# A change to a kernel

A Trainium2 kernel in raw Bass for eight cores. Each change is traced through the code before it is run; then its result is given, and at the end why.

## The inputs

From the reference program:

~~~python
kernel_name = 'mk_xattn_seq_d4_seqx_r4_b9c2e9'
~~~

The reference program's inputs, by name, type and shape, before any split over the cores:

~~~text
x: float32 [8, 256, 256]
ctx_768: float32 [8, 77, 192]
mask_BxS2_if1: int32 [8, 77]
L0_xattn_ln1_g: float32 [256]
L0_xattn_ln1_b: float32 [256]
L0_xattn_ln2_g: float32 [256]
L0_xattn_ln2_b: float32 [256]
L0_xattn_ln3_g: float32 [256]
L0_xattn_ln3_b: float32 [256]
L0_xattn_sa_wq: float32 [256, 1024]
L0_xattn_sa_wk: float32 [256, 1024]
L0_xattn_sa_wv: float32 [256, 1024]
L0_xattn_sa_wo: float32 [1024, 256]
L0_xattn_sa_bo: float32 [256]
L0_xattn_ca_wq: float32 [256, 1024]
L0_xattn_ca_wk: float32 [192, 1024]
L0_xattn_ca_wv: float32 [192, 1024]
L0_xattn_ca_wo: float32 [1024, 256]
L0_xattn_ca_bo: float32 [256]
L0_xattn_ff_w1: float32 [256, 2048]
L0_xattn_ff_b1: float32 [2048]
L0_xattn_ff_w2: float32 [1024, 256]
L0_xattn_ff_b2: float32 [256]
L1_xattn_wq1: float32 [1024, 256]
L1_xattn_wk1: float32 [1024, 256]
L1_xattn_wv1: float32 [1024, 256]
L1_xattn_wo1: float32 [256, 1024]
L1_xattn_bo1: float32 [256]
L1_xattn_wq2: float32 [1024, 256]
L1_xattn_wk2: float32 [1024, 192]
L1_xattn_wv2: float32 [1024, 192]
L1_xattn_wo2: float32 [256, 1024]
L1_xattn_bo2: float32 [256]
L1_xattn_w_geglu: float32 [2048, 256]
L1_xattn_b_geglu: float32 [2048]
L1_xattn_w_ffout: float32 [256, 1024]
L1_xattn_b_ffout: float32 [256]
L1_xattn_ln1_g: float32 [256]
L1_xattn_ln1_b: float32 [256]
L1_xattn_ln2_g: float32 [256]
L1_xattn_ln2_b: float32 [256]
L1_xattn_ln3_g: float32 [256]
L1_xattn_ln3_b: float32 [256]
L2_xattn_Wq: float32 [256, 2048]
L2_xattn_Wk: float32 [192, 2048]
L2_xattn_Wv: float32 [192, 2048]
L2_xattn_Wo: float32 [2048, 256]
L2_xattn_gamma: float32 [256]
L2_xattn_beta: float32 [256]
L3_xattn_ln1_g: float32 [256]
L3_xattn_ln1_b: float32 [256]
L3_xattn_ln2_g: float32 [256]
L3_xattn_ln2_b: float32 [256]
L3_xattn_ln3_g: float32 [256]
L3_xattn_ln3_b: float32 [256]
L3_xattn_Wq1: float32 [256, 1024]
L3_xattn_Wk1: float32 [256, 1024]
L3_xattn_Wv1: float32 [256, 1024]
L3_xattn_Wo1: float32 [1024, 256]
L3_xattn_bo1: float32 [256]
L3_xattn_Wq2: float32 [256, 1024]
L3_xattn_Wk2: float32 [192, 1024]
L3_xattn_Wv2: float32 [192, 1024]
L3_xattn_Wo2: float32 [1024, 256]
L3_xattn_bo2: float32 [256]
L3_xattn_Wff1: float32 [256, 2048]
L3_xattn_bff1: float32 [2048]
L3_xattn_Wff2: float32 [1024, 256]
L3_xattn_bff2: float32 [256]
~~~

## The kernel

This version passes the check below. Parts that the changes do not touch are left out, as marked.

~~~python
import numpy as np
import concourse.bass as bass
from concourse import mybir
F32 = mybir.dt.float32
F32R = mybir.dt.float32r
I32 = mybir.dt.int32
ALU = mybir.AluOpType
ACT = mybir.ActivationFunctionType
AX = mybir.AxisListType
P = 128
NCORES = 8
SEQ, DM = 256, 256
NKEY, DCTX = 77, 192
KEYP = NKEY + 1
HEADS, DH = 16, 64
DATT = HEADS * DH
SCALE = DH ** -0.5
PAIRS = HEADS // 2
DFF = 4 * DM
FFT = DFF // P
MHEADS, MDH = 8, 256
MPAIRS = MHEADS // 2
MSCALE = MDH ** -0.5
JT = SEQ // P
KT = DM // P
CROWS, CT = 96, DCTX // 96
CHUNK = 1024
NSLOT = 12
NSTAGE = 5
NWHOLE = 6
EPS = 1e-5
MASKED = 2.0 ** 127
BLOCKS = 3
PHASES = [("self", 0), ("cross", 0), ("ff", 0), ("self", 1), ("cross", 1), ("ff", 1), ("masked", 0),
# ... lines 35 to 41 stand in the diff
CHUNKS_OF = {
    "self": ["QK0", "V0", "QK1", "V1", "O0", "QK2", "QK3", "O1"],
    "cross": ["Q0", "O0", "Q1", "O1"],
    "ff": ["GA0", "GA1", "D0", "GA2", "GA3", "D1"],
    "masked": [],
}
CONTEXT = ["K0", "V0", "K1", "V1"]
SPLIT_NAMES = [(_g, _n) for _g, (_kind, _) in enumerate(PHASES) for _n in CHUNKS_OF[_kind]]
WHOLE_NAMES = []
for _g in (1, 2, 4, 5):
    if PHASES[_g][0] == "cross":
        WHOLE_NAMES += [(_g, _n) for _n in CONTEXT]
    WHOLE_NAMES += [(_g, f"{FOLD_NAMES[FOLD_AFTER[_g]]}{_u}") for _u in range(MPAIRS)]
WHOLE_NAMES += [(EARLY_CONTEXT, _n) for _n in CONTEXT]
WHOLE_AFTER = {11: 1, 12: 1, 13: 1, 14: 1, 15: 1, 16: 1, 20: 1, 22: 2, 23: 1, 25: 1, 26: 3, 31: 4, 39: 3, 40: 1, 44: 3, 48: 3}
STREAM = []
for _n, _name in enumerate(SPLIT_NAMES):
    STREAM.append(_name)
    _done = sum(WHOLE_AFTER[_k] for _k in WHOLE_AFTER if _k < _n)
    STREAM += WHOLE_NAMES[_done:_done + WHOLE_AFTER.get(_n, 0)]
# ... lines 62 to 70 left out
def rows_of(i):
    g, name = STREAM[i]
    return CROWS if name[:2] in ("MK", "MV") or (PHASES[g][0] == "cross" and name[0] in "KV") else P
def build(nc, x_in, w_in, ctx_in, mask_in, ln_in, ffb_in, bias_in, mln_in, out):
# ... lines 75 to 80 left out
    X = sb("X", [P, JT, DM])
# ... lines 82 to 84 left out
    lnT = sb("lnT", [P, 2, BLOCKS * 3, KT])
    ffb = sb("ffb", [P, BLOCKS, 2 * FFT])
    bias = sb("bias", [P, 2, DM])
    mln = sb("mln", [P, 2, DM])
# ... lines 89 to 92 left out
    xhat = sb("xhat", [P, JT, DM])
    xT = xhat[:, :, :].rearrange("p j d -> p (j d)").rearrange("p (k t) -> p k t", k=KT)
    hTh, hTl = sb("hTh", [P, KT, SEQ], F32R), sb("hTl", [P, KT, SEQ], F32R)
    kT = sb("kT", [P, PAIRS, 2, KEYP])
    foldT, mkT = sb("foldT", [P, 2 * MHEADS, KEYP]), sb("mkT", [P, 2 * MHEADS, KEYP])
    W32 = sb("W32", [P, NWHOLE, CHUNK])
    qkh, qkl = sb("qkh", [P, 2, 512], F32R), sb("qkl", [P, 2, 512], F32R)
    qkT = sb("qkT", [P, 2, 512])
    V = sb("V", [P, JT, HEADS, DH])
    mv_ = V[0:KEYP, :, :, :].rearrange("p j i d -> p (j i d)")
    Vc = sb("Vc", [NKEY, HEADS, DH])
    prob = sb("prob", [P, 2, 512])
    negmax = sb("negmax", [P, 2, 4])
    probT = sb("probT", [P, 2, 512])
    sums, rsum = sb("sums", [P, 2, 4]), sb("rsum", [P, 2, 4])
    oTh, oTl = sb("oTh", [P, 2, SEQ], F32R), sb("oTl", [P, 2, SEQ], F32R)
    ctx = sb("ctx", [CROWS, CT, KEYP])
    maskint = sb("maskint", [1, NKEY], I32)
    mask32 = sb("mask32", [1, 2, KEYP])
    maskrow = sb("maskrow", [1, 2, KEYP], F32R)
    ones32, ones = sb("ones32", [1, P]), sb("ones", [1, P], F32R)
    warm = sb("warm", [P, 2])
    bankS = [ps("S0"), ps("S1")]
# ... lines 116 to 121 stand in the diff
                "last": [bankO, bankQ, bankT[0], bankA]}
    valuebank = [bankT[0], bankT[1], bankO, bankA]
    gatebank, upbank = [bankT[0], bankT[1], bankQ], [bankS[0], bankS[1], bankM]
    maskedbank = [bankM, bankT[1]]
    keybank = [bankQ, bankO]
    qkbank = [bankQ, bankM]
    x_loaded = [sem("x_loaded0"), sem("x_loaded1")]
    ln_loaded, ctx_loaded, ffb_loaded, mask_loaded, mln_loaded = [
        sem(n) for n in ("ln_loaded", "ctx_loaded", "ffb_loaded", "mask_loaded", "mln_loaded")]
    consts_made, mask_ready, warm_made = sem("consts_made"), sem("mask_ready"), sem("warm_made")
    keys_zeroed, eps_made = sem("keys_zeroed"), sem("eps_made")
    stage_loaded = [sem(f"stage_loaded{i}") for i in range(NSTAGE)]
    first_half_loaded = sem("first_half_loaded")
    scalar_high, vector_split, pool_split = sem("scalar_high"), sem("vector_split"), sem("pool_split")
    pool_high = sem("pool_high")
    bias_loaded = [sem("bias_loaded0"), sem("bias_loaded1")]
    ctx_padded = sem("ctx_padded")
    whole_loaded = [sem(f"whole_loaded{i}") for i in range(NWHOLE)]
    xT_by_act, xT_by_dve = sem("xT_by_act"), sem("xT_by_dve")
    stored = sem("stored")
    x_done, xb_done = sem("x_done"), sem("xb_done")
# ... lines 143 to 147 left out
    fold_ready, fold_done = sem("fold_ready"), sem("fold_done")
    S = {}
    for kind, names in {
        "self": "qk_ready qk_high qk_split v_ready v_by_act v_by_dve s_ready max_ready exp_done sum_inv p_norm "
                "pT_ready pT_by_act pT_by_dve o_ready o_high o_split o_step",
        "cross": "k_ready k_copied v_ready v_copied q_ready q_copied s_ready "
                 "max_ready exp_done sum_inv p_norm pT_ready pT_copied o_ready o_high o_split o_step",
        "ff": "a_ready g_ready gelu_done f_ready f_high f_split f_step",
        "masked": "s_ready max_ready exp_done sum_inv p_norm pT_ready pT_copied o_step r_ready y_ready",
    }.items():
        S[kind] = {n: sem(f"{kind}_{n}") for n in names.split()}
    went_on = {nc.gpsimd.engine: sem("pool_went_on"), nc.vector.engine: sem("dve_went_on")}
    def after(eng, semaphore, count):
        if count > 0:
            eng.wait_ge(semaphore, count)
    def hold(eng, semaphore, count):
        eng.wait_ge(semaphore, count)
        eng.sem_inc(went_on[eng.engine], 1)
    def norms(g):
        return sum(PHASES[i][0] != "masked" for i in range(g + 1))
    def released(i):
        g, name = STREAM[i]
        kind, blk = PHASES[g]
        s, n = S[kind], int(name[-1])
        if name[0] == "M":
            return fold_ready, MPAIRS * FOLD_AFTER[g] + n + 1
# ... lines 174 to 176 left out
        if kind == "cross":
            return {"Q": (s["q_ready"], PAIRS * blk + 4 * n + 4), "K": (s["k_ready"], 2 * blk + n + 1),
                    "V": (s["v_ready"], 2 * blk + n + 1), "O": (s["o_step"], PAIRS * blk + 4 * n + 4)}[name[0]]
        return {"G": (s["a_ready"], FFT * blk + 2 * n + 2), "D": (s["f_step"], FFT * blk + 4 * n + 4)}[name[0]]
# ... lines 181 to 184 left out
    def low(i):
# ... lines 186 to 192 left out
    def arrive(pe, g, name):
        i = INDEX[g, name]
        if i in WHOLE:
            pe.wait_ge(whole_loaded[NTH[i] % NWHOLE], 16 * (NTH[i] // NWHOLE + 1))
        else:
            pe.wait_ge(*split_of(i))
    def w_tile(g, name, lo, n):
        i = INDEX[g, name]
        return high(i)[:, lo:lo + n], low(i)[:, lo:lo + n]
# ... lines 202 to 207 left out
    def product_early(pe, terms, late, high_there, low_there, starts=(0,), between=lambda: None):
        low_passes = []
        for n, (o, lhs, rhs, _) in enumerate(terms):
            if n < len(high_there):
                pe.wait_ge(*high_there[n])
            nc.tensor.matmul(o, lhs[0], rhs[0], start=(n in starts), stop=False, skip_group_check=True)
            nc.tensor.matmul(o, *((lhs[1], rhs[0]) if late else (lhs[0], rhs[1])), start=False, stop=False,
                             skip_group_check=True)
        between()
        for n, (o, lhs, rhs, last) in enumerate(terms):
            if n < len(low_there):
                pe.wait_ge(*low_there[n])
            low_passes.append(nc.tensor.matmul(o, *((lhs[0], rhs[1]) if late else (lhs[1], rhs[0])), start=False,
                                               stop=last, skip_group_check=True))
        return low_passes
    hT = [(hTh[:, k, :], hTl[:, k, :]) for k in range(KT)]
    def hT_there(g):
        return [[(hTh_by_act, norms(g)), (hTh_by_dve, norms(g))],
                [(hT_ready, KT * (norms(g) - 1) + k + 1) for k in range(KT)]]
    def hT_tokens(j):
        return [(hTh[:, k, j * P:(j + 1) * P], hTl[:, k, j * P:(j + 1) * P]) for k in range(KT)]
    def turnbank(g):
        return {"self": (bankM, bankS[1]), "cross": (bankT[0], bankT[1]), "ff": (bankM, bankQ),
                "masked": (bankM, bankT[1])}[PHASES[g][0]]
    def pe_turn_x(pe, g):
        masked = PHASES[g][0] == "masked"
        for _ in range(IDLE_PRODUCTS.get(g, 0)):
            nc.tensor.matmul(bankM[:, 0:P], ident[:, :], ident[:, :], start=True, stop=True)
        source = X if masked else xhat
        for k in range(KT):
            for j in range(JT):
                if k == 0:
                    if masked:
# ... lines 241 to 248 stand in the diff
                    t.then_inc(xT_ready, 1)
    def weigh_pair(pe, s, p, bank, heads, keys, values, there, at=0):
        for k, v in enumerate(values):
            for hh in range(2):
                if k == 0 and hh < len(there):
                    pe.wait_ge(*there[hh])
                m = nc.tensor.matmul(bank[hh * DH:(hh + 1) * DH, at:at + SEQ], v[:, 2 * p + hh, :],
                                     probT[0:keys, heads[hh][0], heads[hh][1] + k * SEQ:heads[hh][1] + (k + 1) * SEQ],
                                     start=(k == 0), stop=(k == len(values) - 1), skip_group_check=True)
        m.then_inc(s["o_ready"], 1)
    def o_project(pe, s, g, r, p):
        if p % 4 == 0:
            arrive(pe, g, f"O{p // 4}")
        if p == 0:
            after(pe, x_done, JT * g)
        rhs = w_tile(g, f"O{p // 4}", (p % 4) * DM, DM)
        terms = [(accum[:, j, :], [o[:, p % 2, j * P:(j + 1) * P] for o in (oTh, oTl)], rhs, p == PAIRS - 1)
                 for j in range(JT)]
        product_early(pe, terms, 0, [(s["o_high"], PAIRS * r + p + 1)], [(s["o_split"], PAIRS * r + p + 1)],
                      starts=(0,) if p == 0 else ())[-1].then_inc(s["o_step"], 1)
    def pairbank(g, p):
        return bankO if (g, p) == (0, 1) else bankQ
    def pe_self(pe, g):
        s, r = S["self"], PHASES[g][1]
        def qk(p):
            if p % 2 == 0 and INDEX[g, f"QK{p // 2}"] != BY_SCALAR[0]:
                arrive(pe, g, f"QK{p // 2}")
            if p > 0:
                pe.wait_ge(s["qk_split"], PAIRS * r + p)
            if p == 0:
                after(pe, fold_done, folded_before(g) - 1)
                if g + 1 == EARLY_CONTEXT:
                    pe.wait_ge(S["cross"]["k_copied"], 2 * r + 1)
            terms = [(bankQ[:, half * SEQ:(half + 1) * SEQ],
                      w_tile(g, f"QK{p // 2}", half * 512 + k * 256 + (p % 2) * P, P), hT[k], k == KT - 1)
                     for k in range(KT) for half in range(2)]
            there = [[signal for signal in part for half in range(2)] for part in hT_there(g)] if p == 0 else ((), ())
            product_early(pe, terms, 1, *there)[-1].then_inc(s["qk_ready"], 1)
        def first_pairs():
            def term(p, half, k, q, h, **kw):
                return nc.tensor.matmul(pairbank(g, p)[:, half * SEQ:(half + 1) * SEQ],
                                        w_tile(g, "QK0", half * 512 + k * 256 + p * P, P)[q], hT[k][h],
                                        skip_group_check=True, **kw)
            high_there, low_there = hT_there(g)
            for half in range(2):
                pe.wait_ge(scalar_high, half + 1)
                for k in range(KT):
                    if half == 0:
                        pe.wait_ge(*high_there[k])
                    for p in range(2):
                        term(p, half, k, 0, 0, start=(half == 0 and k == 0), stop=False)
            for k in range(KT):
                pe.wait_ge(*low_there[k])
                for p in range(2):
                    for half in range(2):
                        term(p, half, k, 0, 1, start=False, stop=False)
            for half in range(2):
                pe.wait_ge(vector_split, half + 1)
                for p in range(2):
                    for k in range(KT):
                        m = term(p, half, k, 1, 0, start=False, stop=(k == KT - 1))
                    if half == 1:
# ... lines 311 to 316 stand in the diff
                pe.wait_ge(scalar_high, 2 * BY_SCALAR.index(INDEX[g, f"V{half}"]) + 2)
                if n == 2:
                    pe.wait_ge(s["qk_split"], 2)
                w = [w_tile(g, f"V{half}", k * 512, 512) for k in range(KT)]
                for m, (h, q) in enumerate(((0, 0), (1, 0), (0, 1))):
                    for j in range(JT):
                        for k in range(KT):
                            if m == 2 and j == 0 and k == 0:
                                arrive(pe, g, f"V{half}")
                            v = nc.tensor.matmul(valuebank[n + j][:, :], hT_tokens(j)[k][h], w[k][q],
                                                 start=(m == 0 and k == 0), stop=(m == 2 and k == KT - 1),
                                                 skip_group_check=True)
                        if m == 2:
                            v.then_inc(s["v_ready"], 1)
                return
            if j == 0:
                arrive(pe, g, f"V{half}")
            if n == 2 and g + 1 == EARLY_CONTEXT:
                pe.wait_ge(S["cross"]["k_copied"], 2 * r + 2)
            if n == 3:
                after(pe, fold_done, folded_before(g))
            for k in range(KT):
                m = product(valuebank[n][:, :], hT_tokens(j)[k], w_tile(g, f"V{half}", k * 512, 512),
                            start=(k == 0), stop=(k == KT - 1))
            m.then_inc(s["v_ready"], 1)
        def scores(p):
            pe.wait_ge(s["qk_high"], PAIRS * r + p + 1)
            if p == 0:
                after(pe, fold_done, folded_before(g))
                if g + 1 == EARLY_CONTEXT:
                    pe.wait_ge(S["cross"]["v_copied"], 2 * r + 2)
# ... lines 348 to 351 left out
            for n, (q, k) in enumerate(((qkh, qkh), (qkl, qkh), (qkh, qkl))):
# ... lines 353 to 360 left out
        def turn(h):
# ... lines 362 to 366 left out
            for k in range(JT):
                for j in range(JT):
                    t = nc.tensor.transpose(bankT[h % 2][:, k * SEQ + j * P:k * SEQ + (j + 1) * P],
# ... lines 370 to 372 left out
        def weigh(p):
            after(pe, s["o_split"], PAIRS * r + p)
# ... lines 375 to 377 left out
            there = [(s[n], PAIRS * r + p + 1) for n in ("pT_by_act", "pT_by_dve")]
            weigh_pair(pe, s, p, bankO, [(0, 0), (1, 0)], P, [V[:, j, :, :] for j in range(JT)], there)
        if g == 0:
            first_pairs()
        else:
            qk(0)
        values(0)
        values(1)
        scores(0)
        if g > 0:
            qk(1)
        values(2)
        values(3)
        for p in range(PAIRS):
            if p + 1 < PAIRS:
                scores(p + 1)
            turn(2 * p)
            if p == PAIRS - 1:
                o_project(pe, s, g, r, PAIRS - 3)
            turn(2 * p + 1)
            if p + 2 < PAIRS:
# ... lines 399 to 406 stand in the diff
        o_project(pe, s, g, r, PAIRS - 1)
        if g + 1 != EARLY_CONTEXT:
            cross_values(pe, g + 1, 0, (1, 2, 3))
            cross_keys(pe, g + 1, 1)
        if g + 1 in FOLD_AFTER:
            fold_unit(pe, g + 1, 0, (0,))
        pe_turn_x(pe, g + 1)
        if g + 1 in FOLD_AFTER:
            fold_unit(pe, g + 1, 0, (1,))
    def cross_keys(pe, g, half):
        s, r = S["cross"], PHASES[g][1]
        arrive(pe, g, f"K{half}")
        if r == 0 and half == 0:
            pe.wait_ge(ctx_loaded, 16)
            pe.wait_ge(ctx_padded, 1)
        for i in range(4):
            for c in range(CT):
                m = nc.tensor.matmul(keybank[half][:, i * KEYP:(i + 1) * KEYP],
                                     whole_tile(g, f"K{half}", c * 512 + i * P, P), ctx[:, c, :],
# ... lines 426 to 432 stand in the diff
            arrive(pe, g, f"V{half}")
        for q in quarters:
            n, c = q // CT * SEQ, q % CT
            m = nc.tensor.matmul(cross_valuebank(g, half)[0:NKEY, n:n + SEQ], ctx[:, c, 0:NKEY],
                                 whole_tile(g, f"V{half}", c * 512 + n, SEQ), start=(c == 0), stop=(c == CT - 1))
        if 3 in quarters:
            m.then_inc(s["v_ready"], 1)
    def pe_cross(pe, g):
        s, r = S["cross"], PHASES[g][1]
        def query(p):
            if p % 4 == 0:
                arrive(pe, g, f"Q{p // 4}")
# ... lines 445 to 452 stand in the diff
            if p >= 2:
                pe.wait_ge(s["p_norm"], PAIRS * r + p - 1)
            if p == 0 and g in FOLD_AFTER:
                pe.wait_ge(fold_done, folded_before(g) + 1)
            if p == 1:
                pe.wait_ge(s["v_copied"], 2 * r + 1)
            u = p % 2
            pe.wait_ge(s["q_copied"], PAIRS * r + p + 1)
            for j in range(JT):
                m = nc.tensor.matmul(bankS[u][:, j * 2 * KEYP:(j + 1) * 2 * KEYP], qkT[:, u, j * P:(j + 1) * P],
                                     kT[:, p, :, :].rearrange("p e c -> p (e c)"), start=True, stop=True)
            m.then_inc(s["s_ready"], 1)
        def turn(p):
            pe.wait_ge(s["p_norm"], PAIRS * r + p + 1)
            if p >= 2:
                pe.wait_ge(s["pT_copied"], PAIRS * r + p - 1)
            turn_quad(p % 2, bankT[p % 2]).then_inc(s["pT_ready"], 1)
        def weigh(p):
            after(pe, s["o_split"], PAIRS * r + p - p % 2)
            if p == 0:
                pe.wait_ge(s["v_copied"], 2 * r + 2)
# ... lines 474 to 481 stand in the diff
        if g != EARLY_CONTEXT:
            pe.wait_ge(x_done, JT * g)
            cross_values(pe, g, 1)
        query(3)
        for a in range(0, PAIRS, 2):
            for p in (a, a + 1):
                if p + 2 < PAIRS:
                    scores(p + 2)
                turn(p)
            for p in (a, a + 1):
                if p + 4 < PAIRS:
                    query(p + 4)
            last = a + 2 == PAIRS
            for p in (a, a + 1):
                if p >= 2:
                    o_project(pe, s, g, r, p - 2)
                if last:
                    weigh(p)
            for p in (a, a + 1):
                if not last:
                    weigh(p)
        o_project(pe, s, g, r, PAIRS - 2)
        o_project(pe, s, g, r, PAIRS - 1)
        pe_fold(pe, g)
    def query_bank(p):
        return qkbank[p % 2][:, 0:SEQ]
# ... lines 508 to 513 left out
    def folded_before(g):
        return MPAIRS * sum(i < g for i in FOLD_AFTER)
    def fold_bank(g, u):
        return foldbank["last" if g + 1 == MASKED_PHASE else PHASES[g][0]][u]
    def fold_unit(pe, g, u, parts=(0, 1)):
        stage_ = FOLD_AFTER[g]
        name = f"{FOLD_NAMES[stage_]}{u}"
        if 0 in parts:
            arrive(pe, g, name)
        bank = fold_bank(g, u)
        if bank is bankA:
            pe.wait_ge(x_done, JT * (g + 1))
        if stage_ > 0 and stage_ != 2:
            pe.wait_ge(fold_done, MPAIRS * (stage_ - 1) + u + 1)
# ... lines 528 to 534 left out
        elif stage_ == 1:
            for k in range(KT):
                for hh in range(2):
                    i = 2 * k + hh
                    for d in range(2):
                        m = nc.tensor.matmul(bank[:, i * KEYP:(i + 1) * KEYP],
                                             whole_tile(g, name, (2 * hh + d) * DM + k * P, P),
                                             foldT[:, 4 * u + 2 * hh + d, :], start=(d == 0), stop=(d == 1))
        else:
            for hh in range(2):
                for d in range(2):
                    m = nc.tensor.matmul(bank[0:KEYP, hh * DM:(hh + 1) * DM], foldT[:, 4 * u + 2 * hh + d, :],
                                         whole_tile(g, name, (2 * hh + d) * DM, DM), start=(d == 0), stop=(d == 1))
        if 1 in parts:
            m.then_inc(fold_ready, 1)
    def pe_fold(pe, g):
        ahead = MPAIRS - 2 if g + 1 == MASKED_PHASE else MPAIRS - 1
# ... lines 552 to 554 left out
        if g + 1 < len(PHASES):
            pe_turn_x(pe, g + 1)
        if g in FOLD_AFTER:
            for u in range(ahead, MPAIRS):
                fold_unit(pe, g, u)
    def pe_ff(pe, g):
        s, r = S["ff"], PHASES[g][1]
        def up(i):
            if i % 2 == 0:
                arrive(pe, g, f"GA{i // 2}")
            after(pe, s["f_split"], FFT * r + i - 2)
            if i < 2:
                after(pe, fold_done, folded_before(g) - 1 + i)
            terms = [(bank[i % 3][:, 0:SEQ], w_tile(g, f"GA{i // 2}", half * 512 + k * 256 + (i % 2) * P, P), hT[k],
                      k == KT - 1) for half, bank in enumerate((gatebank, upbank)) for k in range(KT)]
            if i == 0:
                there = [[signal for signal in part for half in range(2)] for part in hT_there(g)]
                low = product_early(pe, [terms[half * KT + k] for k in range(KT) for half in range(2)], 1, *there,
                                    starts=(0, 1))
                low[-2].then_inc(s["g_ready"], 1)
            else:
                low = product_early(pe, terms[:KT], 1, (), ()) + product_early(pe, terms[KT:], 1, (), ())
                low[KT - 1].then_inc(s["g_ready"], 1)
            low[-1].then_inc(s["a_ready"], 1)
        def down(i):
            if i % 4 == 0:
                arrive(pe, g, f"D{i // 4}")
# ... lines 582 to 591 stand in the diff
            up(i)
            down(i - 2)
        if g in FOLD_AFTER:
            fold_unit(pe, g, 0)
        down(FFT - 2)
        down(FFT - 1)
        pe_fold(pe, g)
    def pe_masked(pe, g):
        s = S["masked"]
        def scores(u):
            if u == 0:
                pe.wait_ge(fold_done, MPAIRS * 2)
            for j in range(JT):
                o = scorebank[u][:, j * 2 * KEYP:(j + 1) * 2 * KEYP]
                for k in range(KT):
                    if u == 0 and j == 0:
                        pe.wait_ge((xT_by_act, xT_by_dve)[k], 1)
                    m = nc.tensor.matmul(o, xT[:, k, j * P:(j + 1) * P],
                                         mkT[:, 4 * u + 2 * k:4 * u + 2 * k + 2, :].rearrange("p i c -> p (i c)"),
                                         start=False, stop=(k == KT - 1), skip_group_check=True)
            m.then_inc(s["s_ready"], 1)
        def turn(u):
# ... lines 614 to 616 left out
            after(pe, s["pT_copied"], u - 1)
            turn_quad(u % 2, maskedbank[u % 2]).then_inc(s["pT_ready"], 1)
        def weigh(u):
            if u == 0:
                pe.wait_ge(fold_done, MPAIRS * 4)
            pe.wait_ge(s["pT_copied"], u + 1)
            for j in range(JT):
                for hh in range(2):
                    i = quad_of(j, hh)
                    m = nc.tensor.matmul(accum[:, j, :], probT[0:NKEY, u % 2, i * P:(i + 1) * P],
                                         mv_[0:NKEY, (2 * u + hh) * MDH:(2 * u + hh + 1) * MDH],
                                         start=(u == 0 and j == 0 and hh == 0), stop=(u == MPAIRS - 1 and hh == 1),
                                         skip_group_check=True)
            m.then_inc(s["o_step"], 1)
        def mask(u):
            if u == 0:
                pe.wait_ge(mask_ready, 3)
            if u == 2:
                pe.wait_ge(fold_done, MPAIRS * 3 + 2)
            for j in range(JT):
                nc.tensor.matmul(scorebank[u][:, j * 2 * KEYP:(j + 1) * 2 * KEYP], ones[:, :],
                                 maskrow[:, :, :].rearrange("p e c -> p (e c)"), start=(j == 0), stop=False,
                                 skip_group_check=True)
        for u in range(MPAIRS):
            mask(u)
# ... lines 642 to 647 stand in the diff
                scores(u + 3)
            if u >= 1:
# ... lines 650 to 656 stand in the diff
        cross_values(pe, EARLY_CONTEXT, 1, (2, 3))
    def copy(o, i):
        return nc.scalar.activation(o, i, ACT.Copy)
    def act_split(act, i, halves_=range(2)):
        for half in halves_:
            if i == SPLIT[0] and half == 0:
                act.wait_ge(first_half_loaded, 16)
            else:
                act.wait_ge(*stage_arrival(i))
            part = slice(half * CHUNK // 2, (half + 1) * CHUNK // 2)
            copy(high(i)[:, part], staged(i)[:, part]).then_inc(scalar_high, 1)
    def act_xhat(act, g):
        act.wait_ge(xhat_centred, norms(g))
        act.wait_ge(rstd_ready, g + 1)
        nc.scalar.activation(xhat[:, 1, :], xhat[:, 1, :], ACT.Copy, scale=rstd[:, 1:2]).then_inc(xhat_by_act, 1)
    def act_hT_high(act, g, between=lambda: None):
        n = norms(g)
        act.wait_ge(xT_ready, KT * g + 1)
        gain, offset = gain_of(g, 0)
# ... lines 676 to 682 left out
    def act_x_copy(act, g):
        act.wait_ge(xT_ready, KT * g + 1)
        copy(xT[:, 0, :], turnbank(g)[0][:, 0:SEQ]).then_inc(xT_by_act, 1)
    def act_o_high(act, s, r, p, bank=bankO):
        act.wait_ge(s["o_ready"], PAIRS * r + p + 1)
        after(act, s["o_step"], PAIRS * r + p - 1)
        copy(oTh[:, p % 2, :], bank[:, 0:SEQ]).then_inc(s["o_high"], 1)
    def act_bias(act, g):
        n = norms(g) + 1
        if PHASES[g][0] != "masked" and n < norms(len(PHASES) - 1):
            after(act, xb_done, n - 1)
            act.dma_start(bias[:, n % 2, :], bias_in[n:n + 1, :].partition_broadcast(P)).then_inc(bias_loaded[n % 2], 16)
    def act_k_copy(act, r, half):
        s = S["cross"]
# ... lines 697 to 702 left out
    def act_cross_v(act, g, half):
        s, r = S["cross"], PHASES[g][1]
        act.wait_ge(s["v_ready"], 2 * r + half + 1)
        copy(Vc[:, 8 * half:8 * half + 8, :], bank_pairs(cross_valuebank(g, half), NKEY)).then_inc(s["v_copied"], 1)
    def act_self(act, g):
        s, r = S["self"], PHASES[g][1]
        c = S["cross"]
        def qk_high(p):
            act.wait_ge(s["qk_ready"], PAIRS * r + p + 1)
            after(act, s["s_ready"], PAIRS * r + p - 1)
            bank = pairbank(g, p)
            nc.scalar.activation(qkh[:, p % 2, 0:SEQ], bank[:, 0:SEQ], ACT.Copy, scale=SCALE)
            copy(qkh[:, p % 2, SEQ:512], bank[:, SEQ:512]).then_inc(s["qk_high"], 1)
# ... lines 716 to 728 left out
        def pT_copy(h):
            act.wait_ge(s["pT_ready"], HEADS * r + h + 1)
            after(act, s["o_ready"], PAIRS * r + h // 2)
            copy(probT[:, h % 2, :], bankT[h % 2][:, :]).then_inc(s["pT_by_act"], 1)
# ... lines 733 to 746 left out
        for p in range(PAIRS):
# ... lines 748 to 754 left out
            if p + 2 == PAIRS and g + 1 != EARLY_CONTEXT:
                act_k_copy(act, r, 0)
            act_o_high(act, s, r, p)
        if g + 1 != EARLY_CONTEXT:
# ... lines 759 to 761 left out
        if g + 1 != EARLY_CONTEXT:
# ... lines 763 to 774 left out
    def act_cross(act, g):
        s, r = S["cross"], PHASES[g][1]
        def q_copy(p):
            act.wait_ge(s["q_ready"], PAIRS * r + p + 1)
            after(act, s["s_ready"], PAIRS * r + p - 1)
            nc.scalar.activation(qkT[:, p % 2, 0:SEQ], query_bank(p), ACT.Copy, scale=SCALE)\
                .then_inc(s["q_copied"], 1)
        def exps(p):
            act.wait_ge(s["max_ready"], PAIRS * r + p + 1)
            for j in range(JT):
                e = exp_tiles(p % 2, bankS[p % 2], j)
            e.then_inc(s["exp_done"], 1)
        def group_high(a):
            act.wait_ge(s["o_ready"], PAIRS * r + a + 2)
            after(act, s["o_step"], PAIRS * r + a)
            copy(oTh[:, :, :].rearrange("p u t -> p (u t)"), bankO[:, :]).then_inc(s["o_high"], 2)
# ... lines 791 to 795 left out
        if g != EARLY_CONTEXT:
# ... lines 797 to 820 left out
    def act_fold_copy(act, g, u):
        stage_ = FOLD_AFTER[g]
        act.wait_ge(fold_ready, MPAIRS * stage_ + u + 1)
# ... lines 824 to 830 left out
        i.then_inc(fold_done, 1)
    def act_fold(act, g, before_last=lambda: None, table=None):
# ... lines 833 to 838 left out
        if folds and PHASES[g][0] != "cross":
# ... lines 840 to 846 left out
        elif g + 1 < len(PHASES):
# ... lines 848 to 852 left out
    def act_ff(act, g):
        s, r = S["ff"], PHASES[g][1]
        if r == 0:
            act.wait_ge(ffb_loaded, 16)
        def gelu(i):
            act.wait_ge(s["g_ready"], FFT * r + i + 1)
            after(act, s["f_ready"], FFT * r + i - 1)
            nc.scalar.activation(prob[:, i % 2, 0:SEQ], gatebank[i % 3][:, 0:SEQ], ACT.Gelu,
                                 bias=ffb[:, r, FFT + i:FFT + i + 1]).then_inc(s["gelu_done"], 1)
        def f_high(i):
            act.wait_ge(s["f_ready"], FFT * r + i + 1)
            after(act, s["f_step"], FFT * r + i - 1)
            copy(qkh[:, i % 2, 0:SEQ], upbank[i % 3][:, 0:SEQ]).then_inc(s["f_high"], 1)
        for i in range(FFT):
            gelu(i)
            f_high(i)
        act_fold(act, g, table=ACT.Exp if g + 1 < len(PHASES) else None)
        act_bias(act, g)
    def act_masked(act, g):
        s = S["masked"]
# ... lines 873 to 877 left out
        for u in range(MPAIRS):
            exps(u)
        act_k_copy(act, BLOCKS - 1, 0)
        act_cross_v(act, EARLY_CONTEXT, 0)
# ... lines 882 to 884 left out
        act_cross_v(act, EARLY_CONTEXT, 1)
    def minus(o, a, high_):
        return nc.vector.tensor_tensor(o, a, high_.bitcast(F32), ALU.subtract)
    def dve_split(dve, i, halves_=range(2)):
        for half in halves_:
            dve.wait_ge(scalar_high, 2 * BY_SCALAR.index(i) + half + 1)
            part = slice(half * CHUNK // 2, (half + 1) * CHUNK // 2)
            minus(low(i)[:, part], staged(i)[:, part], high(i)[:, part]).then_inc(vector_split, 1)
    def dve_stats(dve, n, written):
        for j in range(JT):
            hold(dve, *written(j))
            nc.vector.bn_stats(bnst[:, j, 0:6], X[:, j, :]).then_inc(bn_ready, 1)
# ... lines 897 to 900 left out
    def dve_xhat(dve, g):
        nc.vector.tensor_scalar(xhat[:, 1, :], X[:, 1, :], mv[:, 1, 0:1], None, ALU.subtract).then_inc(xhat_centred, 1)
        dve.wait_ge(rstd_ready, g + 1)
        nc.vector.tensor_scalar(xhat[:, 0, :], X[:, 0, :], mv[:, 0, 0:1], rstd[:, 0:1],
                                ALU.subtract, ALU.mult).then_inc(xhat_ready, 1)
    def gain_of(g, k):
        kind, blk = PHASES[g]
        row = blk * 3 + ("self", "cross", "ff").index(kind)
        return lnT[:, 0, row, k:k + 1], lnT[:, 1, row, k:k + 1]
    def gain_of(g, k):
        kind, blk = PHASES[g]
        row = blk * 3 + ("self", "cross", "ff").index(kind)
        return lnT[:, 0, row, k:k + 1], lnT[:, 1, row, k:k + 1]
    def dve_hT_low(dve, g):
        n = norms(g)
        first, second = [bank[:, 0:SEQ] for bank in turnbank(g)]
        dve.wait_ge(xT_ready, KT * (g + 1))
        nc.vector.tensor_scalar(hTh[:, 1, :], second, *gain_of(g, 1), ALU.mult, ALU.add).then_inc(hTh_by_dve, 1)
        dve.wait_ge(hTh_by_act, n)
        nc.vector.tensor_scalar(first, first, *gain_of(g, 0), ALU.mult, ALU.add).then_inc(hT32_by_dve, 1)
# ... lines 921 to 924 left out
    def dve_norm_into(dve, g):
        if PHASES[g][0] == "masked":
            dve.wait_ge(xT_ready, KT * (g + 1))
            nc.vector.tensor_copy(xT[:, 1, :], turnbank(g)[1][:, 0:SEQ]).then_inc(xT_by_dve, 1)
        else:
            dve_stats(dve, g, lambda j: (x_done, JT * (g - 1) + j + 1))
            dve_xhat(dve, g)
            dve_hT_low(dve, g)
    def dve_mask(dve):
        dve.wait_ge(mask_loaded, 16)
        dve.wait_ge(consts_made, 2)
        for e in range(2):
            i = nc.vector.tensor_scalar(mask32[:, e, 0:NKEY], maskint[:, :], 0.0, 1.0, ALU.not_equal, ALU.subtract)
        i.then_inc(mask_ready, 1)
        dve.wait_ge(mask_ready, 1)
        nc.vector.tensor_scalar(maskrow[:, :, :], mask32[:, :, :], MASKED, None, ALU.mult).then_inc(mask_ready, 1)
        nc.vector.tensor_copy(ones[:, :], ones32[:, :]).then_inc(mask_ready, 1)
    def dve_o_low(dve, s, r, p, bank=bankO):
        dve.wait_ge(s["o_high"], PAIRS * r + p + 1)
        minus(oTl[:, p % 2, :], bank[:, 0:SEQ], oTh[:, p % 2, :]).then_inc(s["o_split"], 1)
    def dve_residual(dve, g, step, count):
# ... lines 946 to 952 stand in the diff
        def maxima(h):
            dve.wait_ge(s["s_ready"], PAIRS * r + h // 2 + 1)
            nc.vector.tensor_reduce(negmax[:, h % 2, 0:JT], headbank[h % 3][:, :].rearrange("p (j k) -> p j k", j=JT),
                                    AX.X, ALU.max, negate=True).then_inc(s["max_ready"], 1)
        def v_copy(n):
            half, j = n // 2, n % 2
            dve.wait_ge(s["v_ready"], 4 * r + n + 1)
            nc.vector.tensor_copy(value_columns(P, j, half), bank_pairs(valuebank[n], P)).then_inc(s["v_by_dve"], 1)
        def normalise(h):
            u, at = h // 2 % 2, slice(2 * (h % 2), 2 * (h % 2) + 2)
            dve.wait_ge(s["exp_done"], HEADS * r + h + 1)
            nc.vector.reciprocal(rsum[:, u, at], sums[:, u, at]).then_inc(s["sum_inv"], 1)
            dve.wait_ge(s["sum_inv"], HEADS * r + h + 1)
            after(dve, s["pT_ready"], HEADS * r + h - 1)
            nc.vector.tensor_tensor(prob[:, h % 2, :].rearrange("p (j k) -> p j k", j=JT),
                                    headbank[h % 3][:, :].rearrange("p (j k) -> p j k", j=JT),
                                    rsum[:, u, at].unsqueeze(2).broadcast_to([P, JT, SEQ]), ALU.mult)\
                .then_inc(s["p_norm"], 1)
        def pT_copy(h):
            dve.wait_ge(s["pT_ready"], HEADS * r + h + 1)
            after(dve, s["o_ready"], PAIRS * r + h // 2)
            nc.vector.tensor_copy(probT[:, h % 2, :], bankT[h % 2][:, :]).then_inc(s["pT_by_dve"], 1)
        def qk_low(p):
            dve.wait_ge(s["qk_high"], PAIRS * r + p + 1)
            bank = pairbank(g, p)
            nc.vector.scalar_tensor_tensor(qkl[:, p % 2, 0:SEQ], bank[:, 0:SEQ], SCALE, qkh[:, p % 2, 0:SEQ].bitcast(F32),
                                           ALU.mult, ALU.subtract)
            minus(qkl[:, p % 2, SEQ:512], bank[:, SEQ:512], qkh[:, p % 2, SEQ:512]).then_inc(s["qk_split"], 1)
# ... lines 981 to 1007 left out
        dve_stats(dve, g + 1, lambda j: (x_done, JT * g + j + 1))
# ... lines 1009 to 1014 left out
    def dve_cross(dve, g):
        s, r = S["cross"], PHASES[g][1]
        def maxima(p):
            dve.wait_ge(s["s_ready"], PAIRS * r + p + 1)
            nc.vector.tensor_reduce(negmax[:, p % 2, :], bank_quad(bankS[p % 2]), AX.X, ALU.max, negate=True)\
                .then_inc(s["max_ready"], 1)
        def pT_copy(p):
            after(dve, s["o_ready"], PAIRS * r + p - 1)
            pT_copy_quad(dve, s, PAIRS * r, p, bankT[p % 2])
        def normalise(p):
            after(dve, s["pT_ready"], PAIRS * r + p - 1)
            normalise_quad(dve, s, PAIRS * r, p, bankS[p % 2])
        def group_low(a):
            dve.wait_ge(s["o_high"], PAIRS * r + a + 2)
            minus(oTl[:, :, :].rearrange("p u t -> p (u t)"), bankO[:, :], oTh[:, :, :].rearrange("p u t -> p (u t)"))                .then_inc(s["o_split"], 2)
# ... lines 1030 to 1058 left out
    def dve_ff(dve, g):
        s, r = S["ff"], PHASES[g][1]
        def gate(i):
            dve.wait_ge(s["a_ready"], FFT * r + i + 1)
            dve.wait_ge(s["gelu_done"], FFT * r + i + 1)
            a = upbank[i % 3][:, 0:SEQ]
            nc.vector.scalar_tensor_tensor(a, a, ffb[:, r, i:i + 1], prob[:, i % 2, 0:SEQ], ALU.add, ALU.mult)\
                .then_inc(s["f_ready"], 1)
        def f_low(i):
            dve.wait_ge(s["f_high"], FFT * r + i + 1)
            minus(qkl[:, i % 2, 0:SEQ], upbank[i % 3][:, 0:SEQ], qkh[:, i % 2, 0:SEQ]).then_inc(s["f_split"], 1)
        for i in range(FFT):
            gate(i)
            f_low(i)
        dve_residual(dve, g, s["f_step"], FFT * (r + 1))
        if g + 1 < len(PHASES):
            dve_norm_into(dve, g + 1)
    def dve_masked(dve, g):
        s = S["masked"]
        def maxima(u):
# ... lines 1079 to 1081 left out
            nc.vector.tensor_reduce(negmax[:, u % 2, :], bank_quad(scorebank[u]), AX.X, ALU.max, negate=True)\
                .then_inc(s["max_ready"], 1)
        def normalise(u):
            after(dve, s["pT_ready"], u - 1)
            normalise_quad(dve, s, 0, u, scorebank[u])
        def pT_copy(u):
            after(dve, s["o_step"], u - 1)
# ... lines 1089 to 1094 left out
        for u in range(MPAIRS):
# ... lines 1096 to 1098 left out
            if u + 2 < MPAIRS:
                normalise(u + 2)
        dve.wait_ge(s["o_step"], MPAIRS)
        for j in range(JT):
            nc.vector.tensor_tensor(X[:, j, :], accum[:, j, :], X[:, j, :], ALU.add).then_inc(s["r_ready"], 1)
        dve_stats(dve, g, lambda j: (s["r_ready"], j + 1))
        dve.wait_ge(mln_loaded, 32)
        for j in range(JT):
            hold(dve, ln_stats, JT * g + j + 1)
            nc.vector.scalar_tensor_tensor(X[:, j, :], X[:, j, :], mv[:, j, 0:1], mln[:, 0, :], ALU.subtract, ALU.mult)\
                .then_inc(s["y_ready"], 1)
        dve.wait_ge(rstd_ready, g + 1)
        for j in range(JT):
            dve.wait_ge(s["y_ready"], j + 1)
            nc.vector.scalar_tensor_tensor(X[:, j, :], X[:, j, :], rstd[:, j:j + 1], mln[:, 1, :], ALU.mult, ALU.add)\
                .then_inc(x_done, 1)
        dve_stats(dve, g + 1, lambda j: (x_done, JT * g + j + 1))
# ... lines 1116 to 1120 left out
    def pool_bias(pool, g):
# ... lines 1122 to 1124 left out
        nc.gpsimd.tensor_tensor(X[:, :, :], X[:, :, :], bias[:, n % 2:n % 2 + 1, :].broadcast_to([P, JT, DM]), ALU.add)\
            .then_inc(xb_done, 1)
    def pool_stream(pool, g, chunks, between):
        if PHASES[g][0] != "masked":
            hold(pool, xhat_ready, norms(g))
        for n, i in enumerate(chunks):
# ... lines 1131 to 1140 left out
            nc.gpsimd.tensor_tensor(low(i), staged(i), high(i).bitcast(F32), ALU.subtract).then_inc(pool_split, 1)
        if len(chunks) <= 2:
            between()
    def pool_between(pool, g):
        kind = PHASES[g][0]
        if kind != "masked":
            pool_bias(pool, g)
    PE = {"self": pe_self, "cross": pe_cross, "ff": pe_ff, "masked": pe_masked}
    ACTE = {"self": act_self, "cross": act_cross, "ff": act_ff, "masked": act_masked}
    DVE = {"self": dve_self, "cross": dve_cross, "ff": dve_ff, "masked": dve_masked}
    x_tiles = x_in.rearrange("(t p) d -> p t d", p=P)
    out_tiles = out.rearrange("(t p) d -> p t d", p=P)
    with nc.Block() as block:
        @block.sync
        def _(sp):
            sp.dma_start(X[:, 0, :], x_tiles[:, 0, :]).then_inc(x_loaded[0], 16)
# ... lines 1157 to 1175 left out
            for j in range(JT):
                sp.wait_ge(x_done, JT * (len(PHASES) - 1) + j + 1)
                sp.dma_start(out_tiles[:, j, :], X[:, j, :]).then_inc(stored, 16)
            sp.wait_ge(stored, 16 * JT)
        @block.gpsimd
        def _(pool):
# ... lines 1182 to 1190 left out
            for g, (kind, _) in enumerate(PHASES):
# ... lines 1192 to 1198 left out
        def _(act):
            act.dma_start(X[:, 1, :], x_tiles[:, 1, :]).then_inc(x_loaded[1], 16)
# ... lines 1201 to 1209 left out
            for g, (kind, _) in enumerate(PHASES):
                ACTE[kind](act, g)
        @block.vector
        def _(dve):
# ... lines 1214 to 1216 left out
            nc.vector.memset(bnst[:, :, 8:9], DM * EPS).then_inc(eps_made, 1)
# ... lines 1218 to 1225 left out
            for g, (kind, _) in enumerate(PHASES):
                DVE[kind](dve, g)
        @block.tensor
        def _(pe):
# ... lines 1230 to 1234 left out
            for _ in range(WARM_PRODUCTS):
                nc.tensor.matmul(bankS[0][:, 0:P], ident[:, :], ident[:, :], start=True, stop=True)
            for g, (kind, _) in enumerate(PHASES):
# ... lines 1238 to 1241 left out
def chunks_of_phase(kind, w):
# ... lines 1243 to 1253 left out
    if kind == "cross":
# ... lines 1255 to 1264 left out
    if kind == "masked":
        for u in range(MPAIRS):
# ... lines 1267 to 1271 left out
def kernel(**inputs):
# ... lines 1273 to 1281 left out
    for blk, (pre, (ns, turned)) in enumerate(names.items()):
        w = [a[pre + n].T if turned else a[pre + n] for n in ns]
        parts["self", blk] = chunks_of_phase("self", dict(zip("qkvo", w[0:4])))
        parts["cross", blk] = chunks_of_phase("cross", dict(zip("qkvo", w[4:8])))
        parts["ff", blk] = chunks_of_phase("ff", {"up": w[8], "down": w[9]})
    folds = chunks_of_phase("masked", {n: a[f"L2_xattn_W{n}"] for n in "qkvo"})
    w = np.stack([folds[n] if n[0] == "M" else parts[PHASES[g]][n] for g, n in STREAM])
    blocks = ("L0_xattn_", "L1_xattn_", "L3_xattn_")
    ln = np.stack([np.stack([a[f"{pre}ln{i}_{c}"] for pre in blocks for i in (1, 2, 3)]) for c in "gb"])
    ln = ln.reshape(2, BLOCKS * 3, KT, P).transpose(3, 0, 1, 2)
    ffb = np.stack([a["L0_xattn_ff_b1"], a["L1_xattn_b_geglu"], a["L3_xattn_bff1"]])
    ffb = ffb.reshape(BLOCKS, 2 * FFT, P).transpose(2, 0, 1)
# ... lines 1294 to 1306 left out
    out = nc.dram_tensor("out", (SEQ, DM), F32, kind="ExternalOutput").ap()
# ... lines 1308 to 1310 left out
~~~

## The check

Each version is built for the chip and then run in the instruction-level simulator with its race detector on. The run must end, and the outputs must be finite and agree with the reference within bounds. A version can fail by a data race, a semaphore race, a deadlock, NaN or inf, wrong values, a read of memory that it has not written, or a refusal by the build. The simulator fills memory that was never written with NaN and refuses most reads of bytes that still belong to an earlier tile.

## Change 1, to the kernel above

~~~diff
--- before.py
+++ after.py
@@ -35,7 +35,7 @@
           ("self", 2), ("cross", 2), ("ff", 2)]
 MASKED_PHASE = 6
 WARM_PRODUCTS = 5
-IDLE_PRODUCTS = {8: 13, 9: 13}
+IDLE_PRODUCTS = {8: 17, 9: 17}
 EARLY_CONTEXT = MASKED_PHASE + 2
 FOLD_AFTER = {1: 0, 2: 1, 4: 2, 5: 3}
 FOLD_NAMES = ("MK", "MQ", "MV", "MO")
@@ -116,6 +116,8 @@
     bankT = [ps("T0"), ps("T1")]
     bankQ, bankO, bankM, bankA = ps("Q"), ps("O_ps"), ps("M"), ps("A")
     accum = bankA[:, :].rearrange("p (j d) -> p j d", j=JT)
+    def down_sum(g, j):
+        return bankO[:, 0:DM] if g == len(PHASES) - 1 and j == 1 else accum[:, j, :]
     scorebank = [bankS[0], bankS[1], bankQ, bankO]
     headbank = [bankS[0], bankS[1], bankM]
     foldbank = {"cross": [bankS[0], bankT[0], bankS[0], bankS[1]], "ff": [bankO, bankQ, bankS[0], bankA],
@@ -241,8 +243,6 @@
                         pe.wait_ge(x_done, JT * (g - 1) + j + 1)
                     else:
                         pe.wait_ge((xhat_ready, xhat_by_act)[j], norms(g))
-                if k == 1 and g + 1 == EARLY_CONTEXT:
-                    pe.wait_ge(S["cross"]["v_copied"], 2 * PHASES[EARLY_CONTEXT][1] + 1)
                 t = nc.tensor.transpose(turnbank(g)[k][:, j * P:(j + 1) * P], source[:, j, k * P:(k + 1) * P],
                                         ident[:, :])
                 if j == JT - 1:
@@ -311,6 +311,8 @@
                         m.then_inc(s["qk_ready"], 1)
         def values(n):
             half, j = n // 2, n % 2
+            if n == 0 and g + 1 == EARLY_CONTEXT:
+                pe.wait_ge(S["cross"]["v_copied"], 2 * r + 1)
             if g == 0:
                 if j == 1:
                     return
@@ -399,8 +401,10 @@
                 qk(p + 2)
             elif p + 2 == PAIRS and g + 1 != EARLY_CONTEXT:
                 cross_keys(pe, g + 1, 0)
-            if p >= 1 and p != PAIRS - 2:
+            if p >= 1 and p < PAIRS - 3 or p == PAIRS - 1:
                 o_project(pe, s, g, r, p - 1)
+            elif p == (PAIRS - 2 if g + 1 == EARLY_CONTEXT else PAIRS - 3):
+                o_project(pe, s, g, r, PAIRS - 4)
             weigh(p)
         if g + 1 != EARLY_CONTEXT:
             cross_values(pe, g + 1, 0, (0,))
@@ -426,7 +430,9 @@
                                      start=(c == 0), stop=(c == CT - 1))
         m.then_inc(s["k_ready"], 1)
     def cross_valuebank(g, half):
-        return bankS[1] if half == 0 else bankS[0] if g == EARLY_CONTEXT else bankA
+        if g == EARLY_CONTEXT:
+            return (bankT[0], bankS[0])[half]
+        return (bankS[1], bankA)[half]
     def cross_values(pe, g, half, quarters=range(4)):
         s, r = S["cross"], PHASES[g][1]
         if 0 in quarters:
@@ -445,8 +451,15 @@
             after(pe, s["q_copied"], PAIRS * r + p - 1)
             terms = [(query_bank(p), w_tile(g, f"Q{p // 4}", k * 512 + (p % 4) * P, P), hT[k], k == KT - 1)
                      for k in range(KT)]
-            low = product_early(pe, terms, 1, *(hT_there(g) if p == 0 else ((), ())))
-            low[-1].then_inc(s["q_ready"], 1)
+            product_early(pe, terms, 1, (), ())[-1].then_inc(s["q_ready"], 1)
+        def first_queries():
+            arrive(pe, g, "Q0")
+            after(pe, s["q_copied"], PAIRS * r)
+            terms = [(query_bank(p), w_tile(g, "Q0", k * 512 + p * P, P), hT[k], k == KT - 1)
+                     for p in range(2) for k in range(KT)]
+            low = product_early(pe, terms, 1, *hT_there(g), starts=(0, KT))
+            for p in range(2):
+                low[KT * p + KT - 1].then_inc(s["q_ready"], 1)
         def scores(p):
             if p in (0, PAIRS // 2):
                 pe.wait_ge(s["k_copied"], 2 * r + 1 + p // (PAIRS // 2))
@@ -474,8 +487,7 @@
                 pe.wait_ge(s["k_copied"], 2 * r + 2)
             weigh_pair(pe, s, p, bankM if p == PAIRS - 1 else bankO, [(p % 2, 0), (p % 2, SEQ)], NKEY, [Vc[:, :, :]],
                        [(s["pT_copied"], PAIRS * r + p + 1)], 0 if p == PAIRS - 1 else p % 2 * SEQ)
-        query(0)
-        query(1)
+        first_queries()
         scores(0)
         query(2)
         scores(1)
@@ -582,10 +594,15 @@
             if i == 0:
                 after(pe, x_done, JT * g)
             rhs = w_tile(g, f"D{i // 4}", (i % 4) * DM, DM)
-            terms = [(accum[:, j, :], [f[:, i % 2, j * P:(j + 1) * P] for f in (qkh, qkl)], rhs, i == FFT - 1)
+            terms = [(down_sum(g, j), [f[:, i % 2, j * P:(j + 1) * P] for f in (qkh, qkl)], rhs, i == FFT - 1)
                      for j in range(JT)]
-            product_early(pe, terms, 0, [(s["f_high"], FFT * r + i + 1)], [(s["f_split"], FFT * r + i + 1)],
-                          starts=(0,) if i == 0 else ())[-1].then_inc(s["f_step"], 1)
+            there = (s["f_high"], FFT * r + i + 1), (s["f_split"], FFT * r + i + 1)
+            if (g, i) == (len(PHASES) - 1, FFT - 1):
+                for j in range(JT):
+                    product_early(pe, terms[j:j + 1], 0, there[0:1], there[1:2], starts=())[-1].then_inc(s["f_step"], 1)
+                return
+            product_early(pe, terms, 0, there[0:1], there[1:2],
+                          starts=() if i > 0 else (0, 1) if g == len(PHASES) - 1 else (0,))[-1].then_inc(s["f_step"], 1)
         up(0)
         up(1)
         for i in range(2, FFT):
@@ -642,6 +659,8 @@
         scores(0)
         scores(1)
         scores(2)
+        pe.wait_ge(fold_done, MPAIRS * 3 + 3)
+        cross_values(pe, EARLY_CONTEXT, 0, (0,))
         for u in range(MPAIRS):
             turn(u)
             if u + 3 < MPAIRS:
@@ -650,7 +669,7 @@
                 weigh(u - 1)
         weigh(MPAIRS - 1)
         cross_keys(pe, EARLY_CONTEXT, 0)
-        cross_values(pe, EARLY_CONTEXT, 0)
+        cross_values(pe, EARLY_CONTEXT, 0, (1, 2, 3))
         cross_keys(pe, EARLY_CONTEXT, 1)
         cross_values(pe, EARLY_CONTEXT, 1, (0, 1))
         pe_turn_x(pe, g + 1)
@@ -946,7 +965,9 @@
         dve.wait_ge(step, count)
         dve.wait_ge(xb_done, norms(g))
         for j in range(JT):
-            nc.vector.tensor_tensor(X[:, j, :], accum[:, j, :], X[:, j, :], ALU.add).then_inc(x_done, 1)
+            if j == 1 and g == len(PHASES) - 1:
+                dve.wait_ge(step, count + 1)
+            nc.vector.tensor_tensor(X[:, j, :], down_sum(g, j), X[:, j, :], ALU.add).then_inc(x_done, 1)
     def dve_self(dve, g):
         s, r = S["self"], PHASES[g][1]
         c = S["cross"]
~~~

### Trace

1. The hunks in order:
   - `IDLE_PRODUCTS` goes from 13 to 17 for phases 8 and 9 (bankM).
   - `down_sum` puts token half 1 of phase 9 in bankO.
   - `pe_turn_x` loses the `v_copied` wait before bankS[1].
   - `values(0)` of phase 7 gains a `v_copied` wait.
   - `o_project(PAIRS - 4)` moves for phase 7.
   - `cross_valuebank` gives phase 8 bankT[0] and bankS[0].
   - `first_queries` merges queries 0 and 1 (bankQ, bankM).
   - `down` uses `down_sum` and splits its last step, with one more `f_step`.
   - `pe_masked` issues quarter 0 of the early values after `scores(2)`, behind `fold_done`.
   - `dve_residual` reads `down_sum` and waits for `count + 1`.

2. Idle products write bankM from TensorE in `pe_turn_x(8)` and `pe_turn_x(9)`. Does anyone still read bankM? Before phase 9, `o_project(7)` waits for `o_split` of pair 7, which is the DVE read of bankM. Before phase 8, bankM held head 14 of phase 7 (14 % 3 = 2), already normalised and turned by then. Four more products at the same place add no new pair of accesses.

3. `down_sum(9, 1)` is `bankO[:, 0:DM]`, 256 fp32 of one bank. Phase 9 uses T0, T1 and Q for gates and S0, S1 and M for ups, and 9 is not in `FOLD_AFTER`. The last readers of bankO are `group_high` and `group_low` of phase 8. `down(0)` waits `x_done` 18, which follows the phase 8 residual and therefore every `o_step` and `o_split`. BankO is free.

4. Accumulation flags there: for i = 0 in phase 9, `starts` is (0, 1), so term 0 starts bankA and term 1 starts bankO. They are separate banks, so neither clears the other's bits; the Trainium skill on PSUM gives the whole 2 KiB bank as what a starting matmul clears. For i = 1 to 6 `starts=()`, and for i = 7 each single-term call passes `starts=()`, so nothing is cleared again. Other phases keep (0,) at i = 0, as before.

5. `f_step` by hand: phases 2 and 5 give 16. In phase 9, i = 0..6 gives 23, i = 7 with j = 0 gives 24, with j = 1 gives 25. `dve_residual` waits 24, reads bankA for j = 0, then waits 25 and reads bankO. The increments sit on matmuls, which the skill's TensorE page says start and complete in program order, so 24 does mean that half 0 is finished. While DVE reads bankA, TensorE writes only bankO, so there is no bank conflict. `released` for D1 needs 24, but D1 of phase 9 is the last split chunk, and `f_high` never waits above 22. `there[0:1]` is a one-element tuple of a (semaphore, count) pair, the form `product_early` indexes.

6. Does dropping the `v_copied` wait expose bankS[1]? In `pe_turn_x(7)`, `turnbank` is (bankM, bankS[1]), and k = 1 writes bankS[1]. The early half 0 was there before; now `cross_valuebank(8, 0)` is bankT[0] and half 1 is bankS[0]. What remains in bankS[1] is masked score 1, whose DVE read precedes `pT_copied` 2, which `weigh(1)` waits for. Nothing else is left in it.

7. BankT[0] takes over the hazard. Its next writer is `values(0)` of phase 7 (`valuebank[0]`). The new wait there is `v_copied` ≥ 2·2 + 1 = 5, which is the ACT copy of half 0. ACT increments it only from `act_cross_v`, in order. `scores(0)` still waits 6 for bankS[0].

8. Before the early quarter, bankT[0] held fold unit 2 of stage 3 (`"last": [bankO, bankQ, bankT[0], bankA]`). The new wait is `fold_done` ≥ 15, units 0 to 2 of that stage. The masked turns use bankM and bankT[1], scores use S0, S1, Q and O, and weighing uses bankA. So quarter 0 (c = 0, start, columns 0:256) stays untouched until quarter 1 adds c = 1. Quarter 2 then starts columns 256:512 after columns 0:256 are complete. `v_ready` is incremented once, on quarter 3, and the call with (1, 2, 3) skips `arrive`, which (0,) already did.

9. Can `fold_done` 15 hang? `pe_fold(5)` issues all four units before `pe_masked`, and `act_fold` precedes `act_masked`. `weigh(0)` needs 16 anyway.

10. Can `arrive(V0)` hang, being now ahead of `turn(0)`? V0 is whole chunk 25, slot 1; the prior user is chunk 19 (MV3), released by `fold_ready` 12. In the stream V0 stands after split 48. Staging 48 needs split 43 done (5 stages), and that needs the slot of split 31 (12 slots), GA1 of phase 5, released in phase 5. If GpSimd split chunk 43 only after `xhat_ready` of phase 7, the masked phase could not finish and the wait would close a cycle. Which phase takes chunk 43 is in left-out lines. The printed lines show its slot freed in phase 5 and no hold in the masked stream, so no cycle is shown.

11. `o_project` in phase 7: p = 1..4 give pairs 0..3, p = 5 gives none, p = 6 gives 4, p = 7 gives 5 and 6, and then 7 follows. Each occurs once. For the other self phases p = 5 still gives 4. Does `weigh(5)` before `o_project(4)` damage anything? `act_o_high(5)` writes slot 1 after `o_step` 8r + 4, that is pairs 0..3 done; pair 4 sits in slot 0. `act_o_high(6)` needs `o_step` 8r + 5, and `o_project(4)` is issued before `weigh(6)`. BankO reuse is guarded by `o_split`. No wait turns circular.

12. `first_queries`: `q_copied` 8r covers both old waits. Terms are n = 0, 1 into bankQ and n = 2, 3 into bankM, with starts at 0 and 2. High waits fall at n = 0 and 1, and low waits likewise, so both k halves of hT are there before n = 2. `low[1]` and `low[3]` carry stop and `q_ready`. BankQ still holds keys of half 0 in phases 1 and 4; the ACT copy of them precedes `hTh_by_act` on ACT's queue, which n = 0 waits for. Query 1's earlier start in bankM follows the head 14 work closed in step 2.

13. The riskiest new access is the early quarter in bankT[0]; `fold_done` 15 closes it in front and `v_copied` 5 behind. The one open point is where chunk 43 is split, a possible hang that the printed lines do not show. The forecast is a pass.

Verdict before the run: it passes the check (chance of passing: 81 in 100).

### Result

The version passed the check. It also gave the right result on a Trainium2 chip.

## Why change 1 passed

A near version failed with a data race:

~~~text
PsumBankConflict: PSUM bank conflict (core 0): PE WRITE(T0) and the earlier Activation READ(T0) both use PSUM bank 2, partitions 0-31, and nothing orders them: the earlier instruction is Activation instruction #323 and engine PE is only synchronized with Activation instructions through #322.
Prior Instruction I-1259 : ACT Activation wait:S[fold_ready]>=15 out=[dt.float32@V_set+1024:[[2048, 78], [1, 512]]] in=[dt.float32@T0_set:[[512, 78], [1, 512]], 0, 1, 0] func=ActivationFunctionType.Copy  update:S[fold_done]++1
[cut]
~~~

From that version to this one:

~~~diff
--- before.py
+++ after.py
@@ -660,4 +660,5 @@
         scores(1)
         scores(2)
+        pe.wait_ge(fold_done, MPAIRS * 3 + 3)
         cross_values(pe, EARLY_CONTEXT, 0, (0,))
         for u in range(MPAIRS):
~~~

The easiest place to break is PSUM bank T0. `cross_valuebank` now gives `(bankT[0], bankS[0])[half]` for the early context. `pe_masked` writes quarter 0 into T0 right after `scores(2)`. T0 had just held fold unit 2 of the last stage (`"last": [bankO, bankQ, bankT[0], bankA]`), which ScalarE copies out.

Before this point TensorE has only waited for `MPAIRS * 3 + 2` = 14, in `mask(2)`. That covers units 0 and 1. The added `pe.wait_ge(fold_done, MPAIRS * 3 + 3)` asks for 15, so unit 2's copy is finished before the write.

The near version lacks only that line. Its message names the pair: a PE write to T0 against an Activation read of T0 that waits `fold_ready` ≥ 15 and adds one to `fold_done`. That is the copy of unit 2, #323, while PE was synchronized only through #322. The deciding rule is the message's own: two engines on one bank and partitions need an order. The PSUM page of the Trainium skill says the same by bank and 32-partition quadrant, and adds that the chip does not arbitrate.

At the other end, `values(0)` overwrites T0 only after `v_copied` reaches 5.

The trace in hindsight. The forecast was right. Step 8 decided it: it put fold unit 2 in T0 and closed the new write with `fold_done` ≥ 15, exactly the line whose absence raced in the near version. Step 7 closed the later end with `v_copied` 5. Two steps misname code without harm to their conclusions. Step 9 says that `pe_fold(5)` issues all four fold units, but `pe_ff` issues unit 0 itself, by `fold_unit(pe, g, 0)`, before it calls `pe_fold`; all four still come before `pe_masked`. Step 3 names `group_high` and `group_low` as the last readers of bankO, but they take two pairs from the whole bank and `weigh` puts pair 7 in bankM, so the read of pair 6 from bankO must be a separate one in left-out lines; `x_done` 18 covers it too. The pass settles step 10's open doubt for the simulator: the early `arrive` on V0 does not hang. That step rested on left-out lines about where chunk 43 is split.

To carry over. When a product into a PSUM bank is issued earlier, find the bank's last reader on another engine and check that the writer's engine has waited for that very read's count, or for a later one that covers it, not just for the one before it.
